# A change to a kernel

A Trainium2 kernel in Tile. Each change is traced through the code before it is run; then its result is given, and at the end why.

## The inputs

From the reference program:

~~~python
kernel_name = 'mk_prb_d1_jaxref_r4_0970cb'
_drawn_inputs = setup_inputs
def setup_inputs(seed: int=0):
    np.random.seed(seed)
    _w = jnp.asarray
    def _L0_attn_setup():
        import jax, jax.numpy as jnp
        import numpy as np
        B, L, D = (2, 512, 256)
        H, HD = (16, 64)
        LD = 64
        key = jax.random.key(seed)
        ks = jax.random.split(key, 6)
        s = lambda fan_in: 1.0 / np.sqrt(fan_in)
        x_bld = jax.random.normal(ks[0], (B, L, D), dtype=jnp.float32)
        Wq = jax.random.normal(ks[1], (D, H, HD), dtype=jnp.float32) * s(D)
        Wkv_down = jax.random.normal(ks[2], (D, LD), dtype=jnp.float32) * s(D)
        Wk_up = jax.random.normal(ks[3], (LD, H, HD), dtype=jnp.float32) * s(LD)
        Wv_up = jax.random.normal(ks[4], (LD, H, HD), dtype=jnp.float32) * s(LD)
        Wout = jax.random.normal(ks[5], (H, HD, D), dtype=jnp.float32) * s(H * HD)
        return {'x_bld': x_bld, 'Wq': Wq, 'Wkv_down': Wkv_down, 'Wk_up': Wk_up, 'Wv_up': Wv_up, 'Wout': Wout}
    _L0_attn_in = _L0_attn_setup()
    def _L0_ffn_setup():
        import jax, jax.numpy as jnp
        import numpy as np
        D_MODEL = 256
        key = jax.random.key(seed)
        k_x, k_w, k_a1, k_a2 = jax.random.split(key, 4)
        x = jax.random.normal(k_x, (4, 512, D_MODEL), dtype=jnp.float32)
        weight = jax.random.normal(k_w, (D_MODEL, D_MODEL), dtype=jnp.float32) * 0.02
        aux_weight1 = jax.random.normal(k_a1, (D_MODEL, D_MODEL), dtype=jnp.float32) * 0.02
        aux_weight2 = jax.random.normal(k_a2, (D_MODEL, D_MODEL), dtype=jnp.float32) * 0.02
        bias = jnp.zeros((D_MODEL,), dtype=jnp.float32)
        return {'x': x, 'weight': weight, 'aux_weight1': aux_weight1, 'aux_weight2': aux_weight2, 'bias': bias}
    _L0_ffn_in = _L0_ffn_setup()
    _d = {'L0_attn_x_bld': _L0_attn_in['x_bld'], 'L0_attn_Wq': _L0_attn_in['Wq'], 'L0_attn_Wkv_down': _L0_attn_in['Wkv_down'], 'L0_attn_Wk_up': _L0_attn_in['Wk_up'], 'L0_attn_Wv_up': _L0_attn_in['Wv_up'], 'L0_attn_Wout': _L0_attn_in['Wout'], 'L0_ffn_weight': _L0_ffn_in['weight'], 'L0_ffn_aux_weight1': _L0_ffn_in['aux_weight1'], 'L0_ffn_aux_weight2': _L0_ffn_in['aux_weight2'], 'L0_ffn_bias': _L0_ffn_in['bias']}
    _x0 = _d['L0_attn_x_bld']
    _d['L0_attn_x_bld'] = jax.random.normal(jax.random.fold_in(jax.random.key(seed), 1), (8, 1024, 256), dtype=_x0.dtype)
    del _x0
    return _d
def setup_inputs(seed=0):
    import zlib
    import numpy as np
    out = dict(_drawn_inputs(seed))
    spreads = {'L0_ffn_bias': (0.0, 0.1)}
    factors = {}
    for name, (base, spread) in spreads.items():
        noise = np.random.default_rng([zlib.crc32(name.encode()), seed]).standard_normal(out[name].shape)
        drawn = base * np.exp(spread * noise) if base else spread * noise
        out[name] = jnp.asarray(drawn.astype(out[name].dtype))
    for name, factor in factors.items():
        out[name] = (out[name] * factor).astype(out[name].dtype)
    return out
~~~

## The kernel

This version passes the check below. Parts that the changes do not touch are left out, as marked.

~~~python
import math
from contextlib import ExitStack, nullcontext
import concourse.bass as bass
import concourse.tile as tile
from concourse import mybir
from concourse.masks import make_identity
from concourse._compat import with_exitstack
F32 = mybir.dt.float32
FR = mybir.dt.float32r
F16 = mybir.dt.float16
BF = mybir.dt.bfloat16
I32 = mybir.dt.int32
AF = mybir.ActivationFunctionType
ALU = mybir.AluOpType
AX = mybir.AxisListType
PSUM = bass.MemoryType.PSUM
EPS = 1e-5
POOL_LO = 0.95
HI_DVE = 256
MAN = []
XPB = 2
AB = 2
SB = 2
PB = 4
HB = 4
TB = 4
YB = 2
QB = 2
NM = 4
YN = 4
YTB = 2
MOVE = "sync"
TU = (7.5, 14.5)
# ... lines 34 to 39 stand in the diff
VSC = 64.0
@with_exitstack
def kernel_body(
    ctx: ExitStack,
    tc: tile.TileContext,
    x: bass.AP,
    wq: bass.AP,
    wdown: bass.AP,
    wkup: bass.AP,
    wvup: bass.AP,
    wout: bass.AP,
    fw: bass.AP,
    fa1: bass.AP,
    fa2: bass.AP,
    fbias: bass.AP,
    out: bass.AP,
):
    nc = tc.nc
    B, L, D = x.shape
    H = wq.shape[1]
    NP = H // 2
    NQ, NY = min(NM, NP), min(YN, NP)
    NG = NP // NY
    NB = L // 128
    NT = L // 512
    assert D == 256 and wq.shape[2] == 64 and wdown.shape[1] == 64
    const = ctx.enter_context(tc.tile_pool(name="const", bufs=1))
    ident = const.tile([128, 128], F32, name="ident")
    make_identity(nc, ident)
    mask = const.tile([128, 1024], BF, name="mask")
    nc.gpsimd.memset(mask, 0.0)
    nc.gpsimd.affine_select(
        out=mask[:, 896:1024],
        in_=mask[:, 896:1024],
        pattern=[[-1, 128]],
        compare_op=ALU.is_ge,
        fill=-3.0e38,
        base=0,
        channel_multiplier=1,
    )
    GH = const.tile([128, 2, NP, 128], F16, name="GH")
    GL = const.tile([128, 2, NP, 128], F16, name="GL")
    VOH = const.tile([128, NP, 256], F16, name="VOH")
    VOL = const.tile([128, NP, 256], F16, name="VOL")
    WDH = const.tile([128, 2, 128], F16, name="WDH")
    WDL = const.tile([128, 2, 128], F16, name="WDL")
    W3H = const.tile([128, 2, 256], F16, name="W3H")
    W3L = const.tile([128, 2, 256], F16, name="W3L")
    BI = const.tile([2, 256], FR, name="BI")
    ON2 = const.tile([2, 128], FR, name="ON2")
    nc.gpsimd.memset(ON2.bitcast(F32), 1.0)
    IT = const.tile([128, 1], F32, name="IT")
    IS = const.tile([128, 1], F32, name="IS")
    T8 = const.tile([128, 1], F32, name="T8")
    OM = const.tile([128, 1], F32, name="OM")
    TS = const.tile([128, 1], F32, name="TS")
# ... lines 96 to 131 stand in the diff
        )
        yield
        nc.vector.tensor_scalar(
            r.bitcast(I32), r.bitcast(I32), -1, 0x5F3759DF, ALU.mult, ALU.add
        )
        nc.vector.tensor_scalar(v, v, -0.5, None, ALU.mult)
        yield
        for _ in range(3):
            nc.vector.tensor_tensor(w, r, r, ALU.mult)
            yield
            nc.vector.tensor_tensor(w, w, v, ALU.mult)
            yield
            nc.vector.scalar_tensor_tensor(r, w, 1.5, r, ALU.add, ALU.mult)
            yield
        nc.vector.tensor_scalar(r, r, XSC, None, ALU.mult)
# ... lines 147 to 161 stand in the diff
            yield
        xhl = sp.tile([128, 2, 4, 256], F16, tag="xhl", name="xhl", bufs=1)
        XN[b, T] = xp.tile([128, 2, 4, 2, 128], F16, tag="xN", name="xN")
        nc.scalar.copy(xhl[:, 0, :, :], xn)
        yield
        nc.vector.tensor_tensor(xhl[:, 1, :, :], xn, xhl[:, 0, :, :], ALU.subtract)
        nc.sync.dma_start(
            XN[b, T].rearrange("p s k a t -> p (s k a) t"),
            xhl.rearrange("p s k d -> p (s k d)"),
# ... lines 171 to 234 stand in the diff
                pt[:, a * 128 : (a + 1) * 128],
                wd[:, a, :, :].rearrange("p r c -> p (r c)"),
                ident,
# ... lines 238 to 251 stand in the diff
        nc.vector.tensor_tensor(di, di, eG[:, 2:3], ALU.subtract)
        nc.vector.tensor_scalar(di, di, 1, None, ALU.arith_shift_right)
        nc.vector.tensor_scalar(di, di, -(1 << 23), None, ALU.bitwise_and)
# ... lines 255 to 369 stand in the diff
            CKL[b] = xp.tile([64, L], F16, tag="ckl", name="ckl")
            VV[b] = xp.tile([128, NB, 130], F16, tag="vv", name="vv")
            nc.gpsimd.memset(VV[b], 1.0)
        ckh, ckl, vv = CKH[b], CKL[b], VV[b]
        xH, xL = XN[b, T][:, 0, :, :, :], XN[b, T][:, 1, :, :, :]
        cs = slice(T * 512, (T + 1) * 512)
        ps = ps_x.tile([128, 4, 128], F32, tag="px", name="psc")
        n = 0
        for w_, x_ in ((WDH, xH), (WDH, xL), (WDL, xH)):
            for a in range(2):
                nc.tensor.matmul(
                    ps, w_[:, a, :], x_[:, :, a, :], start=(n == 0), stop=(n == 5)
                )
                n += 1
        pf = ps.rearrange("p k t -> p (k t)")
        nc.scalar.activation(ckh[:, cs], pf, AF.Identity, scale=IT)
        nc.vector.scalar_tensor_tensor(
            ckl[:, cs], pf[0:64, :], IT[0:64, :], ckh[0:64, cs], ALU.mult, ALU.subtract
        )
        yield
        vt = sp.tile([128, 512], F16, tag="vt", name="vt", bufs=1)
        nc.scalar.activation(vt, pf, AF.Identity, scale=IS)
        nc.vector.scalar_tensor_tensor(
            vt[64:128, :], pf[64:128, :], IS[64:128, :], vt[64:128, :], ALU.mult, ALU.subtract
        )
        v2 = sp.tile([128, 4, 2, 64], F16, tag="v2", name="v2", bufs=1)
        nc.sync.dma_start(v2.rearrange("p j t c -> p j (t c)"), vt, transpose=True)
        yield
        yield
        nc.vector.tensor_copy(
            vv[:, T * 4 : T * 4 + 4, :].rearrange("p j (t c) -> p j t c", c=65)[:, :, :, 0:64],
            v2,
        )
    def ffn(b, T, ii):
        xH, xL = XN[b, T][:, 0, :, :, :], XN[b, T][:, 1, :, :, :]
        ps = ps_x.tile([128, 256], F32, tag="px", name="psf")
        n = 0
        for x_, w_ in ((xH, W3H), (xL, W3H), (xH, W3L)):
            for a in range(2):
                nc.tensor.matmul(
                    ps, x_[:, ii, a, :], w_[:, a, :], start=(n == 0), stop=False
                )
                n += 1
        nc.tensor.matmul(ps, ON2, BI, start=False, stop=True)
        th = sp.tile([128, 256], F32, tag="th", name="th", bufs=2)
        nc.scalar.activation(th, ps, AF.Tanh, scale=TS)
        xs = xb[b][:, T * 4 + ii, :]
        nc.gpsimd.tensor_tensor(xs, xs, th, ALU.add)
    def proj_q(b, T, p):
        xH, xL = XN[b, T][:, 0, :, :, :], XN[b, T][:, 1, :, :, :]
        g = p // NQ
        if p % NQ == 0:
            QX[b, T, g] = [
                hp.tile([128, NQ, 512], F16, tag=f"q{i}", name=f"q{i}", bufs=QB)
                for i in range(3)
            ]
        q0, q1, qt = QX[b, T, g]
        ps = ps_x.tile([128, 4, 128], F32, tag="px", name="psq")
        n = 0
        for w_, x_ in ((GH, xH), (GH, xL), (GL, xH)):
            for a in range(2):
                nc.tensor.matmul(
                    ps, w_[:, a, p, :], x_[:, :, a, :], start=(n == 0), stop=(n == 5)
                )
                n += 1
        split(q0[:, p % NQ, :], qt[:, p % NQ, :], ps.rearrange("p k t -> p (k t)"), T8)
        if p % NQ == NQ - 1:
            getattr(nc, MOVE).dma_start(q1[0:64, :, :], q0[64:128, :, :])
            getattr(nc, MOVE).dma_start(q1[64:128, :, :], qt[64:128, :, :])
            getattr(nc, MOVE).dma_start(q0[64:128, :, :], qt[0:64, :, :])
        yield
    GROUPS = (
        [(((0, 0), (1, 128), (2, 384), (3, 768)), ((3, 2), (1, 0)))],
        [
            (((4, 0), (7, 640)), ((4,), (7,))),
            (((5, 0), (6, 768)), ((5,), (6,))),
        ],
    )
    class Group:
        pass
    def scores(unit, h, gi):
        b, T, p = unit
        q = QX[b, T, p // NQ][h]
# ... lines 453 to 456 left out
        k.width = sum((i + 1) * 128 for i, _ in pieces)
        k.P = pp.tile([128, 1664], F32, tag="P", name="P", bufs=PB)
        for ti, tl in enumerate(tiles):
            ps = ps_s.tile([128, 1024], F32, tag="ps", name="pss")
            nm = sp.tile([128, 2], F32, tag="nm", name="nm", bufs=8)
            for a, i in enumerate(tl):
                n = (i + 1) * 128
                qs = slice((i % 4) * 128, (i % 4 + 1) * 128)
                v = ps[:, a * 512 : a * 512 + n]
                for c in range(0, n, 512):
                    e = min(c + 512, n)
                    nc.tensor.matmul(
                        v[:, c:e], q[:, p % NQ, qs], CKH[b][:, c:e], start=True, stop=False
                    )
                    nc.tensor.matmul(
                        v[:, c:e], q[0:64, p % NQ, qs], CKL[b][:, c:e], start=False, stop=True
                    )
            for a, i in enumerate(tl):
                n = (i + 1) * 128
                v = ps[:, a * 512 : a * 512 + n]
                nc.vector.tensor_tensor_reduce(
# ... lines 478 to 482 left out
                    op0=ALU.add,
# ... lines 484 to 488 left out
            yield ti, len(tiles)
        W = k.width
        hl = pp.tile([128, 2, 1664], F16, tag="hl", name="hl", bufs=HB)
        k.t = pp.tile([128, 26, 128], F16, tag="hlt", name="hlt", bufs=TB)
# ... lines 493 to 495 left out
        nc.scalar.copy(hi[:, :wh], k.P[:, :wh])
# ... lines 497 to 499 left out
        nc.gpsimd.tensor_tensor(lo[:, :wp_], k.P[:, :wp_], hi[:, :wp_], ALU.subtract)
        if wp_ < W:
            nc.vector.tensor_tensor(lo[:, wp_:], k.P[:, wp_:W], hi[:, wp_:], ALU.subtract)
# ... lines 503 to 505 left out
        fifo.append(k)
    accs = {}
    fifo = []
    todo = []
    def weighted(k, i, o):
        b, T, p = k.unit
        vv = VV[b]
        key = (k.unit, k.h)
        if key not in accs:
            accs[key] = [ps_a.tile([128, 4, 66], F32, tag="acc", name="acc"), 0]
        rec = accs[key]
        acc = rec[0]
        ii = i % 4
        for j in range(i + 1):
            hi = k.t[:, o // 128 + j, :]
            lo = k.t[:, k.nb + o // 128 + j, :]
            f = rec[1] == 0
            rec[1] += 1
            l = rec[1] == 16 * T + 10
            nc.tensor.matmul(acc[:, ii, 0:65], hi, vv[:, j, 0:65], start=f, stop=False)
            nc.tensor.matmul(acc[:, ii, 0:64], hi, vv[:, j, 65:129], start=False, stop=False)
            nc.tensor.matmul(acc[:, ii, 0:65], lo, vv[:, j, 0:65], start=False, stop=l)
        if l:
            g = p // NY
            if (b, T, g) not in Y:
                Y[b, T, g] = hp.tile([128, 4, 2 * NY, 64], F32, tag="y", name="y", bufs=YB)
            rl = sp.tile([128, 4], F32, tag="rl", name="rl", bufs=2)
            nc.vector.reciprocal(rl, acc[:, :, 64])
            nc.vector.tensor_tensor(
                Y[b, T, g][:, :, 2 * (p % NY) + k.h, :],
                acc[:, :, 0:64],
                rl.unsqueeze(2).to_broadcast([128, 4, 64]),
                ALU.mult,
            )
            del accs[key]
            done[b, T, g] = done.get((b, T, g), 0) + 1
    def halve(b, T, g, ii, yt):
        yf = Y[b, T, g][:, ii, :, :].rearrange("p h c -> p (h c)")
        ps = ps_x.tile([128, NY, 128], F32, tag="px", name="psy")
        for k in range(NY):
            nc.tensor.transpose(ps[:, k, :], yf[:, k * 128 : (k + 1) * 128], ident)
        nc.scalar.copy(yt[:, 0, :, :], ps)
        nc.vector.tensor_tensor(yt[:, 1, :, :], ps, yt[:, 0, :, :], ALU.subtract)
    def posts(k):
        hidx, g = divmod(k, NG)
        b, T = halves[hidx]
        yts = []
        for step in range(5):
            if step < 4:
                yts.append(hp.tile([128, 2, NY, 128], F16, tag="yt", name="yt", bufs=YTB))
                halve(b, T, g, step, yts[-1])
                yield
            if step == 0:
                continue
            y0, i = yts[step - 1], T * 4 + step - 1
            po = ps_x.tile([128, 256], F32, tag="px", name="pso")
            n = 0
            for p in range(NY):
                for a, w_ in ((0, VOH), (0, VOL), (1, VOH)):
                    nc.tensor.matmul(
                        po,
                        y0[:, a, p, :],
                        w_[:, g * NY + p, :],
                        start=(n == 0),
                        stop=(n == 3 * NY - 1),
                    )
                    n += 1
            xs = xb[b][:, i, :]
            nc.vector.scalar_tensor_tensor(xs, po, OM, xs, ALU.mult, ALU.add)
            if hidx == len(halves) - 1 and g == NG - 1:
                nc.sync.dma_start(out[b, i * 128 : (i + 1) * 128, :], xs)
            yield
        if hidx < len(halves) - 1 and g == NG - 1:
            nc.sync.dma_start(
                out[b, T * 512 : (T + 1) * 512, :].rearrange("(k p) d -> p k d", p=128),
                xb[b][:, T * 4 : T * 4 + 4, :],
            )
    units = [(b, T, p) for b in range(B) for T in range(NT) for p in range(NP)]
    halves = [(b, T) for b in range(B) for T in range(NT)]
    NU = len(units)
    done = {}
# ... lines 587 to 598 stand in the diff
    for b_, T_, p_ in units:
        tu.append(tu[-1] + TU[T_])
    class Stream:
        def __init__(self, make, at, cost, need=None):
            self.make, self.at, self.cost, self.need = make, at, cost, need
            self.u, self.k, self.g, self.total = 0, 0, None, len(at) - 1
        def pos(self):
            u = self.u
            if u == self.total:
                return self.at[u]
            return self.at[u] + (self.at[u + 1] - self.at[u]) * min(0.999, self.k / self.cost(u))
        def to(self, target):
            while self.u < self.total and self.pos() < target - 1e-6:
                if self.g is None:
                    if self.need:
                        self.need(self.u)
                    self.g = self.make(self.u)
                try:
                    self.k += next(self.g) or 1
                except StopIteration:
                    self.g = None
                    self.u += 1
                    self.k = 0
    NPREP = lambda i: 14 + (NSTAT if halves[i][1] == 0 else 0)
# ... lines 623 to 633 stand in the diff
            todo.extend((k, i, o) for i, o in k.pieces)
        n = -(-len(todo) // (steps - step))
        for _ in range(n):
            weighted(*todo.pop(0))
    seqs = []
    sprep.to(1)
    ET = mybir.EngineType
    man = (
        tc.manual_schedule(engines={getattr(ET, e) for e in MAN}) if MAN else nullcontext()
    )
    with man:
# ... lines 645 to 653 stand in the diff
                for gi in range(ng):
                    for ti, nt in scores(units[u], h, gi):
# ... lines 656 to 663 stand in the diff
                            sprep.to(
                                hidx
                                + 1
                                + min(1.0, max(0.0, hf - PREP_FROM) / (PREP_BY - PREP_FROM))
                            )
                        products(ti, nt, LAG)
# ... lines 670 to 675 stand in the diff
    "L0_attn_Wq",
    "L0_attn_Wkv_down",
    "L0_attn_Wk_up",
    "L0_attn_Wv_up",
    "L0_attn_Wout",
    "L0_ffn_weight",
    "L0_ffn_aux_weight1",
    "L0_ffn_aux_weight2",
    "L0_ffn_bias",
]
_OUTS = [((8, 1024, 256), "float32")]
def kernel(**inputs):
    import numpy as _np
    import concourse.bacc as _bacc
    import concourse.tile as _tile
    from concourse import mybir as _mybir
    from concourse.bass_utils import run_bass_kernel_spmd as _run
    nc = _bacc.Bacc("TRN2", target_bir_lowering=False, num_devices=1)
    arrays, args = {}, []
    for name in _INS:
        a = _np.ascontiguousarray(inputs[name])
        arrays[f"in_{name}_dram"] = a
        args.append(
            nc.dram_tensor(
                f"in_{name}_dram", a.shape, _mybir.dt.from_np(a.dtype), kind="ExternalInput"
            ).ap()
        )
    for i, (shape, dtype) in enumerate(_OUTS):
        dt = _mybir.dt.from_np(_np.dtype(dtype))
        args.append(nc.dram_tensor(f"out_{i}_dram", shape, dt, kind="ExternalOutput").ap())
    with _tile.TileContext(nc, schedule_with_timeline_sim=True) as tc:
        kernel_body(tc, *args)
    r = _run(nc, [arrays], core_ids=[0])
    got = tuple(r.results[0][f"out_{i}_dram"] for i in range(len(_OUTS)))
    return got[0]
~~~

## The check

Each version is built for the chip and then run in the instruction-level simulator with its race detector on. The run must end, and the outputs must be finite and agree with the reference within bounds. A version can fail by a data race, a semaphore race, a deadlock, NaN or inf, wrong values, a read of memory that it has not written, or a refusal by the build. The simulator fills memory that was never written with NaN and refuses most reads of bytes that still belong to an earlier tile. Tile gives a tile its slot at its first write; tiles of one tag take their slots in the order in which the code first writes them, while other ready work may be reordered; a deadlock over slots is found when the kernel is built. The race detector takes semaphore waits and drains, with what follows from them, as order. Queue order serves between TensorE's matmuls and transposes, except in the row-tile case below; on another engine it does not order a compute instruction's write after an earlier compute instruction's read, whatever the distance. It also counts as data races, when nothing orders them, two engines on one PSUM bank and 32-partition quadrant, reads included; two matmuls from different row tiles of one tiling mode into one bank and quadrant; and two Pool instructions in which different Q7 cores both read or both write the same 16 partitions, the cores being counted from each operand's start partition. A wait on an engine's compute instruction covers its earlier compute instructions. Most reads of SBUF or PSUM bytes last written under another tensor's name are refused, padding included.

## Change 1, to the kernel above

~~~diff
--- before.py
+++ after.py
@@ -34,6 +34,7 @@
 AHEAD_Q = 40.0
 LAG = 4
 POST_BY = 0.6
+REST_BY = 3.0
 PREP_FROM = 0.05
 PREP_BY = 0.45
 XSC = 256.0
@@ -96,36 +97,56 @@
     def split(hi, lo, src, scale):
         nc.scalar.activation(hi, src, AF.Identity, scale=scale)
         nc.vector.scalar_tensor_tensor(lo, src, scale, hi, ALU.mult, ALU.subtract)
+    ones16 = const.tile([16, 128], F32, name="ones16")
+    nc.gpsimd.memset(ones16, 1.0)
+    def col(name, n=1, dt=F32):
+        return const.tile([128, n], dt, name=name)
+    def mag(dst, src):
+        nc.vector.tensor_reduce(dst, src, AX.X, ALU.max, apply_absolute_value=True)
+    def powers(m, n, name):
+        t = col(f"{name}t", n)
+        nc.vector.tensor_scalar(t, m, 2.0 ** -40, 2.0 ** 40, ALU.max, ALU.min)
+        e = col(f"{name}e", n, I32)
+        nc.vector.tensor_scalar(e, t.bitcast(I32), 0x7F800000, None, ALU.bitwise_and)
+        iv = col(f"{name}i", n)
+        nc.vector.tensor_scalar(iv.bitcast(I32), e, -1, 254 << 23, ALU.mult, ALU.add)
+        return e.bitcast(F32), e, iv
+    def times(dst, a_, b_, c_):
+        nc.vector.tensor_scalar(dst, a_, b_, c_, ALU.mult, ALU.mult)
+    def blocks_of_two(bd, pk):
+        nc.scalar.copy(bd[0:64, 0:64], pk[0:64, :])
+        nc.vector.tensor_copy(bd[64:128, 64:128], pk[64:128, :])
+        return bd
     xp = ctx.enter_context(tc.tile_pool(name="xp", bufs=2))
     sp = ctx.enter_context(tc.tile_pool(name="sp", bufs=4))
     ps_x = ctx.enter_context(tc.tile_pool(name="ps_x", bufs=XPB, space=PSUM))
     xb, xn_s, CKH, CKL, VV, XN, QX, Y = {}, {}, {}, {}, {}, {}, {}, {}
-    def stats(b):
+    def load(b):
         t = xp.tile([128, NB, 256], F32, tag="x", name="xb")
         xb[b] = t
+        nh = NB // 2
         for h in range(2):
-            nh = NB // 2
             nc.sync.dma_start(
                 t[:, h * nh : (h + 1) * nh, :],
                 x[b, h * nh * 128 : (h + 1) * nh * 128, :].rearrange(
                     "(n p) d -> p n d", p=128
                 ),
             )
-        for _ in range(4):
-            yield
+    def stats(b, i0, n):
+        t = xb[b]
         st = sp.tile([128, NB, 6], F32, tag="bst", name="st", bufs=2)
-        mv = sp.tile([128, NB, 2], F32, tag="mv", name="mv", bufs=2)
-        for i in range(NB):
-            nc.vector.bn_stats(st[:, i, :], t[:, i, :])
-            yield
-        for i in range(NB):
+        mv = sp.tile([128, NB, 2], F32, tag="mv", name="mv", bufs=3)
+        for i in range(n):
+            nc.vector.bn_stats(st[:, i, :], t[:, i0 + i, :])
+            yield
+        for i in range(n):
             nc.vector.bn_aggr(mv[:, i, :], st[:, i, :])
         yield
-        v = sp.tile([128, NB], F32, tag="v", name="v", bufs=2)
-        r = sp.tile([128, NB], F32, tag="r", name="r", bufs=2)
-        w = sp.tile([128, NB], F32, tag="w", name="w", bufs=2)
-        xn_s[b] = (mv, r)
-        nc.vector.tensor_scalar(v, mv[:, :, 1], EPS, None, ALU.add)
+        tl = lambda name: sp.tile([128, NB], F32, tag=name, name=name, bufs=3)[:, 0:n]
+        v, r, w = tl("v"), tl("r"), tl("w")
+        for i in range(n):
+            xn_s[b, i0 + i] = (mv[:, i, 0:1], r[:, i : i + 1])
+        nc.vector.tensor_scalar(v, mv[:, 0:n, 1], EPS, None, ALU.add)
         yield
         nc.vector.tensor_scalar(
             r.bitcast(I32), v.bitcast(I32), 1, None, ALU.arith_shift_right
@@ -147,15 +168,13 @@
         yield
     NSTAT = 4 + NB + 1 + 3 + 10
     def prep_x(b, T):
-        mv, r = xn_s[b]
         xn = sp.tile([128, 4, 256], F32, tag="xn", name="xn", bufs=1)
         for k in range(4):
             i = T * 4 + k
             nc.vector.tensor_scalar(
                 xn[:, k, :],
                 xb[b][:, i, :],
-                mv[:, i, 0:1],
-                r[:, i : i + 1],
+                *xn_s[b, i],
                 ALU.subtract,
                 ALU.mult,
             )
@@ -171,64 +190,64 @@
             transpose=True,
         )
         yield
-    for _ in stats(0):
-        pass
-    for _ in prep_x(0, 0):
-        pass
     with tc.tile_pool(name="wst", bufs=1) as ws, tc.tile_pool(
         name="wrot", bufs=3
     ) as wr, tc.tile_pool(name="wps", bufs=8 - XPB, space=PSUM) as wp:
         wd = ws.tile([128, 2, 2, 64], F32, name="wd")
         wqs = ws.tile([128, 2, H * 64], F32, name="wqs")
         wks = ws.tile([128, H * 64], F32, name="wks")
-        wvs = ws.tile([64, H * 64], F32, name="wvs")
-        wos = ws.tile([128, NP, 256], F32, name="wos")
-        fws = ws.tile([128, 2, 256], F32, name="fws")
-        a1s = ws.tile([128, 2, 256], F32, name="a1s")
-        a2s = ws.tile([128, 2, 256], F32, name="a2s")
-        bs = ws.tile([1, 256], F32, name="bs")
         for r in range(2):
             nc.scalar.dma_start(wd[:, :, r, :], wdown.rearrange("(a p) c -> p a c", p=128))
         for a in range(2):
             nc.scalar.dma_start(
                 wqs[:, a, :], wq[a * 128 : (a + 1) * 128].rearrange("p h k -> p (h k)")
             )
+        xb[0] = xp.tile([128, NB, 256], F32, tag="x", name="xb")
+        nh = NB // 2
+        load_half = lambda h: nc.sync.dma_start(
+            xb[0][:, h * nh : (h + 1) * nh, :],
+            x[0, h * nh * 128 : (h + 1) * nh * 128, :].rearrange("(n p) d -> p n d", p=128),
+        )
+        load_half(0)
         for r in range(2):
             nc.sync.dma_start(
                 wks[r * 64 : r * 64 + 64, :], wkup.rearrange("c h k -> c (h k)")
             )
-        nc.sync.dma_start(wvs, wvup.rearrange("c h k -> c (h k)"))
-        nc.sync.dma_start(wos, wout.rearrange("(p h) k o -> (h k) p o", h=2))
-        nc.scalar.dma_start(fws, fw.rearrange("(a p) d -> p a d", p=128))
-        nc.scalar.dma_start(a1s, fa1.rearrange("(a p) d -> p a d", p=128))
-        nc.scalar.dma_start(a2s, fa2.rearrange("(a p) d -> p a d", p=128))
-        nc.sync.dma_start(bs, fbias.rearrange("(a d) -> a d", a=1))
-        ones16 = ws.tile([16, 128], F32, name="ones16")
-        nc.gpsimd.memset(ones16, 1.0)
-        def col(name, n=1, dt=F32):
-            return ws.tile([128, n], dt, name=name)
-        def mag(dst, src):
-            nc.vector.tensor_reduce(dst, src, AX.X, ALU.max, apply_absolute_value=True)
-        def over_partitions(m, n, name):
-            p1 = wp.tile([16, 128], F32, tag="wp", name=f"{name}p1")
+        load_half(1)
+        for _ in stats(0, 0, nh):
+            pass
+        for _ in prep_x(0, 0):
+            pass
+        def over_partitions(m, n, name, pool=wp, tag="wp"):
+            p1 = pool.tile([16, 128], F32, tag=tag, name=f"{name}p1")
             nc.tensor.transpose(p1[0:n, :], m, ident)
-            m1 = ws.tile([16, 1], F32, name=f"{name}m1")
+            m1 = const.tile([16, 1], F32, name=f"{name}m1")
             nc.vector.tensor_reduce(m1[0:n, :], p1[0:n, :], AX.X, ALU.max)
-            dg = ws.tile([16, 16], F32, name=f"{name}dg")
+            dg = const.tile([16, 16], F32, name=f"{name}dg")
             nc.vector.tensor_scalar(dg[0:n, 0:n], ident[0:n, 0:n], m1[0:n, :], None, ALU.mult)
-            p2 = wp.tile([128, 16], F32, tag="wp", name=f"{name}p2")
+            p2 = pool.tile([128, 16], F32, tag=tag, name=f"{name}p2")
             nc.tensor.matmul(p2[:, 0:n], ones16[0:n, :], dg[0:n, 0:n], start=True, stop=True)
             return p2[:, 0:n]
-        def powers(m, n, name):
-            t = col(f"{name}t", n)
-            nc.vector.tensor_scalar(t, m, 2.0 ** -40, 2.0 ** 40, ALU.max, ALU.min)
-            e = col(f"{name}e", n, I32)
-            nc.vector.tensor_scalar(e, t.bitcast(I32), 0x7F800000, None, ALU.bitwise_and)
-            iv = col(f"{name}i", n)
-            nc.vector.tensor_scalar(iv.bitcast(I32), e, -1, 254 << 23, ALU.mult, ALU.add)
-            return e.bitcast(F32), e, iv
-        def times(dst, a_, b_, c_):
-            nc.vector.tensor_scalar(dst, a_, b_, c_, ALU.mult, ALU.mult)
+        bdk = [ws.tile([128, 128], F32, name=f"bdk{i}") for i in range(4)]
+        for t in bdk:
+            nc.gpsimd.memset(t, 0.0)
+        def stage(p):
+            cs = slice(p * 128, (p + 1) * 128)
+            pq = wp.tile([128, 256], F32, tag="wp", name="pq")
+            for a in range(2):
+                nc.tensor.transpose(pq[:, a * 128 : (a + 1) * 128], wqs[:, a, cs], ident)
+            wqt = wr.tile([128, 256], F32, name="wqt")
+            nc.scalar.copy(wqt, pq)
+            pk = wp.tile([128, 64], F32, tag="wp", name="pk")
+            nc.tensor.transpose(pk, wks[0:64, cs], ident[:64, :64])
+            return wqt, blocks_of_two(bdk[p % 4], pk)
+        def product(p, wqt, bk):
+            pg = wp.tile([128, 2, 128], F32, tag="wp", name="pg")
+            for a in range(2):
+                nc.tensor.matmul(
+                    pg[:, a, :], wqt[:, a * 128 : (a + 1) * 128], bk, start=True, stop=True
+                )
+            return pg
         pt = wp.tile([128, 256], F32, tag="wp", name="pt")
         for a in range(2):
             nc.tensor.transpose(
@@ -238,14 +257,19 @@
             )
         m3 = col("m3", 3)
         mag(m3[:, 0:1], pt)
-        mag(m3[:, 1:2], wks)
         mq2 = col("mq2", 2)
         for a in range(2):
             mag(mq2[:, a : a + 1], wqs[:, a, :])
+        mag(m3[:, 1:2], wks)
         nc.vector.tensor_reduce(m3[:, 2:3], mq2, AX.X, ALU.max)
         g3 = over_partitions(m3, 3, "g3")
+        staged = [stage(0)]
         sc, ec, ic = powers(m3[:, 0:2], 2, "pc")
         sG, eG, iG = powers(g3, 3, "pg")
+        wds, gs = col("wds"), col("gs")
+        times(gs, iG[:, 1:2], iG[:, 2:3], 2.0 ** 7)
+        nc.vector.tensor_scalar(wds, iG[:, 0:1], 2.0 ** 13, None, ALU.mult)
+        split(WDH, WDL, wd.rearrange("p a r c -> p a (r c)"), wds)
         di = col("di", 1, I32)
         nc.vector.tensor_tensor(di, ec[:, 0:1], ec[:, 1:2], ALU.subtract)
         nc.vector.tensor_scalar(di, di, 127 << 23, None, ALU.add)
@@ -255,115 +279,105 @@
         tau, itau = col("tau"), col("itau")
         nc.vector.tensor_scalar(tau.bitcast(I32), di, 127 << 23, None, ALU.add)
         nc.vector.tensor_scalar(itau.bitcast(I32), di, -1, 127 << 23, ALU.mult, ALU.add)
-        wds, gs = col("wds"), col("gs")
-        nc.vector.tensor_scalar(wds, iG[:, 0:1], 2.0 ** 13, None, ALU.mult)
-        times(gs, iG[:, 1:2], iG[:, 2:3], 2.0 ** 7)
         times(IT, sG[:, 0:1], itau, 2.0 ** -13 / XSC)
         times(IS, sG[:, 0:1], ic[:, 0:1], 2.0 ** -13 / XSC * VSC)
         times(T8, sG[:, 1:2], sG[:, 2:3], 2.0 ** -7 / XSC / 8.0)
         nc.vector.tensor_scalar(T8, T8, tau, None, ALU.mult)
-        split(WDH, WDL, wd.rearrange("p a r c -> p a (r c)"), wds)
-        bdk = [ws.tile([128, 128], F32, name=f"bdk{i}") for i in range(4)]
-        bdv = [ws.tile([128, 128], F32, name=f"bdv{i}") for i in range(4)]
-        for t in bdk + bdv:
-            nc.gpsimd.memset(t, 0.0)
-        def blocks_of_two(bd, pk):
-            nc.scalar.copy(bd[0:64, 0:64], pk[0:64, :])
-            nc.vector.tensor_copy(bd[64:128, 64:128], pk[64:128, :])
-            return bd
-        def stage_t(p):
-            cs = slice(p * 128, (p + 1) * 128)
-            pq = wp.tile([128, 256], F32, tag="wp", name="pq")
-            for a in range(2):
-                nc.tensor.transpose(pq[:, a * 128 : (a + 1) * 128], wqs[:, a, cs], ident)
-            wqt = wr.tile([128, 256], F32, name="wqt")
-            nc.scalar.copy(wqt, pq)
-            pk = wp.tile([128, 64], F32, tag="wp", name="pk")
-            nc.tensor.transpose(pk, wks[0:64, cs], ident[:64, :64])
-            return wqt, blocks_of_two(bdk[p % 4], pk)
-        def stage_m(p, wqt, bk):
-            pg = wp.tile([128, 2, 128], F32, tag="wp", name="pg")
-            for a in range(2):
-                nc.tensor.matmul(
-                    pg[:, a, :], wqt[:, a * 128 : (a + 1) * 128], bk, start=True, stop=True
-                )
-            split(GH[:, :, p, :], GL[:, :, p, :], pg, gs)
-        staged = [stage_t(0)]
         for p in range(NP):
             if p + 1 < NP:
-                staged.append(stage_t(p + 1))
-            stage_m(p, *staged[p])
-        wvc = ws.tile([64, H * 64], F32, name="wvc")
-        nc.vector.tensor_scalar(wvc, wvs, sc[0:64, 0:1], 1.0 / VSC, ALU.mult, ALU.mult)
+                staged.append(stage(p + 1))
+            split(GH[:, :, p, :], GL[:, :, p, :], product(p, *staged[p]), gs)
+    hp = ctx.enter_context(tc.tile_pool(name="hp", bufs=2))
+    pp = ctx.enter_context(tc.tile_pool(name="pp", bufs=4))
+    ps_s = ctx.enter_context(tc.tile_pool(name="ps_s", bufs=SB, space=PSUM))
+    ps_a = ctx.enter_context(tc.tile_pool(name="ps_a", bufs=AB, space=PSUM))
+    wrest = ctx.enter_context(tc.tile_pool(name="wrest", bufs=1))
+    fws = wrest.tile([128, 2, 256], F32, name="fws")
+    a1s = wrest.tile([128, 2, 256], F32, name="a1s")
+    a2s = wrest.tile([128, 2, 256], F32, name="a2s")
+    bs = wrest.tile([1, 256], F32, name="bs")
+    bdv = [wrest.tile([128, 128], F32, name=f"bdv{i}") for i in range(2)]
+    for t in bdv:
+        nc.gpsimd.memset(t, 0.0)
+    wst = xp.tile([128, NB, 256], F32, tag="x", name="wst")
+    wvs = wst[0:64, 0 : H // 4, :].rearrange("p a c -> p (a c)")
+    wtt, t1 = wst[:, 4:6, :], wst[:, 6:8, :]
+    wos = hp.tile([128, NP, 256], F32, tag="y", name="wos", bufs=YB)
+    nc.sync.dma_start(wvs, wvup.rearrange("c h k -> c (h k)"))
+    nc.sync.dma_start(wos, wout.rearrange("(p h) k o -> (h k) p o", h=2))
+    nc.scalar.dma_start(fws, fw.rearrange("(a p) d -> p a d", p=128))
+    nc.scalar.dma_start(a1s, fa1.rearrange("(a p) d -> p a d", p=128))
+    nc.scalar.dma_start(a2s, fa2.rearrange("(a p) d -> p a d", p=128))
+    nc.sync.dma_start(bs, fbias.rearrange("(a d) -> a d", a=1))
+    def px(shape, name):
+        return ps_x.tile(shape, F32, tag="px", name=name)
+    def weights():
+        nc.vector.tensor_scalar(wvs, wvs, sc[0:64, 0:1], 1.0 / VSC, ALU.mult, ALU.mult)
+        yield
         m2 = col("m2", 2)
         nc.gpsimd.memset(m2, 0.0)
-        mag(m2[0:64, 0:1], wvc)
-        mag(m2[:, 1:2], wos.rearrange("p a o -> p (a o)"))
-        sV, eV, iV = powers(over_partitions(m2, 2, "g2"), 2, "pv")
+        mag(m2[0:64, 0:1], wvs)
+        yield
+        mw = col("mw", 2)
+        for g in range(2):
+            mag(mw[:, g : g + 1], wos[:, g * NP // 2 : (g + 1) * NP // 2, :].rearrange("p a o -> p (a o)"))
+            yield
+        nc.vector.tensor_reduce(m2[:, 1:2], mw, AX.X, ALU.max)
+        sV, eV, iV = powers(over_partitions(m2, 2, "g2", ps_x, "px"), 2, "pv")
         vos = col("vos")
         times(vos, iV[:, 0:1], iV[:, 1:2], 2.0 ** 7)
         times(OM, sV[:, 0:1], sV[:, 1:2], 2.0 ** -7)
-        def stage_v(p):
-            pk = wp.tile([128, 64], F32, tag="wp", name="pk")
-            nc.tensor.transpose(pk, wvc[:, p * 128 : (p + 1) * 128], ident[:64, :64])
-            return blocks_of_two(bdv[p % 4], pk)
-        staged = [stage_v(0)]
+        yield
         for p in range(NP):
-            if p + 1 < NP:
-                staged.append(stage_v(p + 1))
-            pv = wp.tile([128, 256], F32, tag="wp", name="pv")
-            nc.tensor.matmul(pv, staged[p], wos[:, p, :], start=True, stop=True)
+            pk = px([128, 64], "pk")
+            nc.tensor.transpose(pk, wvs[:, p * 128 : (p + 1) * 128], ident[:64, :64])
+            bd = blocks_of_two(bdv[p % 2], pk)
+            yield
+            pv = px([128, 256], "pv")
+            nc.tensor.matmul(pv, bd, wos[:, p, :], start=True, stop=True)
             split(VOH[:, p, :], VOL[:, p, :], pv, vos)
-        wtt = ws.tile([128, 2, 256], F32, name="wtt")
-        t1 = ws.tile([128, 2, 256], F32, name="t1")
-        w3 = ws.tile([128, 2, 256], F32, name="w3")
+            yield
         for a in range(2):
-            pw = wp.tile([128, 256], F32, tag="wp", name="pw")
+            pw = px([128, 256], "pw")
             for c in range(2):
                 nc.tensor.transpose(
                     pw[:, c * 128 : (c + 1) * 128], fws[:, c, a * 128 : (a + 1) * 128], ident
                 )
             nc.scalar.copy(wtt[:, a, :], pw)
-        for e in range(2):
-            p1 = wp.tile([128, 256], F32, tag="wp", name="p1")
-            for a in range(2):
-                nc.tensor.matmul(
-                    p1,
-                    a1s[:, a, e * 128 : (e + 1) * 128],
-                    wtt[:, a, :],
-                    start=(a == 0),
-                    stop=(a == 1),
-                )
-            nc.scalar.copy(t1[:, e, :], p1)
-        for c in range(2):
-            p3 = wp.tile([128, 256], F32, tag="wp", name="p3")
+        yield
+        for lhs, rhs, dst, name in ((a1s, wtt, t1, "p1"), (t1, a2s, wtt, "p3")):
             for e in range(2):
-                nc.tensor.matmul(
-                    p3,
-                    t1[:, e, c * 128 : (c + 1) * 128],
-                    a2s[:, e, :],
-                    start=(e == 0),
-                    stop=(e == 1),
-                )
-            nc.scalar.copy(w3[:, c, :], p3)
+                ps = px([128, 256], name)
+                for a in range(2):
+                    nc.tensor.matmul(
+                        ps,
+                        lhs[:, a, e * 128 : (e + 1) * 128],
+                        rhs[:, a, :],
+                        start=(a == 0),
+                        stop=(a == 1),
+                    )
+                nc.scalar.copy(dst[:, e, :], ps)
+            yield
         m1 = col("m1")
-        mag(m1, w3.rearrange("p a f -> p (a f)"))
-        sW, eW, iW = powers(over_partitions(m1, 1, "g1"), 1, "pw")
+        mag(m1, wtt.rearrange("p a f -> p (a f)"))
+        yield
+        sW, eW, iW = powers(over_partitions(m1, 1, "g1", ps_x, "px"), 1, "pw")
         w3s = col("w3s")
         nc.vector.tensor_scalar(w3s, iW, 2.0 ** 13, None, ALU.mult)
         nc.vector.tensor_scalar(TS, sW, 2.0 ** -13 / XSC, None, ALU.mult)
-        split(W3H, W3L, w3, w3s)
-        bsc = ws.tile([1, 256], F32, name="bsc")
-        times(bsc, bs, iW[0:1, :], 2.0 ** 13 * XSC)
-        bhl = ws.tile([1, 2, 256], FR, name="bhl")
-        nc.scalar.copy(bhl[:, 0, :], bsc)
-        nc.vector.tensor_tensor(bhl[:, 1, :], bsc, bhl[:, 0, :].bitcast(F32), ALU.subtract)
+        split(W3H, W3L, wtt, w3s)
+        yield
+        times(bs, bs, iW[0:1, :], 2.0 ** 13 * XSC)
+        bhl = const.tile([1, 2, 256], FR, name="bhl")
+        nc.scalar.copy(bhl[:, 0, :], bs)
+        nc.vector.tensor_tensor(bhl[:, 1, :], bs, bhl[:, 0, :].bitcast(F32), ALU.subtract)
         for r in range(2):
             nc.sync.dma_start(BI[r : r + 1, :].bitcast(F32), bhl[:, r, :].bitcast(F32))
-    hp = ctx.enter_context(tc.tile_pool(name="hp", bufs=2))
-    pp = ctx.enter_context(tc.tile_pool(name="pp", bufs=4))
-    ps_s = ctx.enter_context(tc.tile_pool(name="ps_s", bufs=SB, space=PSUM))
-    ps_a = ctx.enter_context(tc.tile_pool(name="ps_a", bufs=AB, space=PSUM))
+        yield
+        for ii in range(4):
+            ffn(0, 0, ii)
+            yield
+    NREST = 5 + 2 * NP + 1 + 2 + 1 + 1 + 1 + 4
     def prep_c(b, T):
         if T == 0:
             CKH[b] = xp.tile([128, L], F16, tag="ckh", name="ckh")
@@ -587,12 +601,19 @@
     def prep(hidx):
         b, T = halves[hidx]
         if T == 0 and b:
-            yield from stats(b)
+            load(b)
+            for _ in range(4):
+                yield
+            yield from stats(b, 0, NB)
+        if hidx == 1:
+            yield from stats(0, NB // 2, NB // 2)
         if hidx:
             yield from prep_x(b, T)
         yield from prep_c(b, T)
         yield
-        for ii in range(4):
+        if hidx:
+            srest.to(1.0)
+        for ii in range(4 if hidx else 0):
             ffn(b, T, ii)
             yield
     tu = [0.0]
@@ -623,11 +644,13 @@
     NPOST = 8
     sprep = Stream(prep, list(range(len(halves) + 1)), NPREP)
     tq = [tu[u // NQ * NQ] - AHEAD_Q - (NQ - 1 - u % NQ) * TU[units[u][1]] for u in range(NU)]
+    tq[0:NQ] = [tu[u] - 4.0 for u in range(NQ)]
     tq.append(tu[NU])
     for u in range(NU - 1, -1, -1):
         tq[u] = min(tq[u], tq[u + 1])
     sq = Stream(lambda u: proj_q(*units[u]), tq, lambda u: 1, lambda u: sprep.to(u // NP + 1))
     spost = Stream(posts, list(range(len(halves) * NG + 1)), lambda i: NPOST)
+    srest = Stream(lambda u: weights(), [0, 1], lambda u: NREST)
     def products(step, steps, lag):
         while fifo and (lag < 0 or fifo[0].seq <= len(seqs) - lag):
             k = fifo.pop(0)
@@ -645,9 +668,8 @@
         for u in range(NU):
             hidx, p = divmod(u, NP)
             T = units[u][1]
-            sq.to(tq[u // NQ * NQ + NQ] if u // NQ * NQ + NQ <= NU else tq[NU])
-            while sq.u < u // NQ * NQ + NQ:
-                sq.to(tq[sq.u] + 1.0)
+            while sq.u < (u // NQ * NQ + NQ if u >= NQ else u + 1):
+                sq.to(tq[sq.u + 1] + 1e-3)
             ng = len(GROUPS[T])
             s = 0
             for h in range(2):
@@ -656,8 +678,11 @@
                         s += 1
                         f = s / (2 * ng * nt)
                         sq.to(tu[u] + (tu[u + 1] - tu[u]) * f)
+                        srest.to(min(1.0, (u + f) / REST_BY))
                         hf = (p + f) / NP
                         gy = u // NY
+                        if gy:
+                            srest.to(1.0)
                         if gy and done.get(halves[(gy - 1) // NG] + ((gy - 1) % NG,), 0) == 2 * NY:
                             spost.to(gy - 1 + min(1.0, (u % NY + f) / NY / POST_BY))
                         if hidx + 1 < len(halves):
@@ -670,6 +695,7 @@
                     seqs.append(0)
                     fifo[-1].seq = len(seqs)
         products(0, 1, -1)
+        srest.to(1.0)
         spost.to(len(halves) * NG)
 _INS = [
     "L0_attn_x_bld",
~~~

### Trace

1. The diff, hunk by hunk.
 - `REST_BY = 3.0` is a new pacing constant.
 - `ones16`, `col`, `mag`, `powers`, `times` and `blocks_of_two` move out; small tiles go from `ws` to `const`.
 - `stats` splits into `load(b)` and `stats(b, i0, n)`; `mv`, `v`, `r`, `w` get 3 buffers; `xn_s` is keyed `(b, i)`.
 - `prep_x` unpacks `*xn_s[b, i]`.
 - The setup block keeps only the G and WD work; `x[0]` is loaded in halves there.
 - The V, out and FFN weight work becomes the generator `weights()`. It uses pool `wrest`, a `wst` tile in tag `x`, `wos` in tag `y`, and PSUM tag `px`.
 - `prep` runs `stats(0, 4, 4)` at `hidx == 1`, drains `srest`, and skips `ffn` at `hidx == 0`.
 - `tq[0:NQ]`, the projection loop, `srest.to` calls and a tail `srest.to(1.0)` change pacing.

2. Statistics. With NB = 8, `nh` = 4. The first call writes `mv[:, 0..3, :]` and columns 0..3 of `r`; its keys are (0,0)..(0,3), which `prep_x(0, 0)` reads. The second, `stats(0, 4, 4)`, stores local indices 0..3 under keys (0,4)..(0,7) and runs before `prep_x(0, 1)`. `mv[:, 0:n, 1]` has n columns and `v` is sliced `[:, 0:n]`, so no unwritten column is read. Later batches use n = 8. For `b >= 1`, one set of statistics lives until `prep_x(b, 1)`, and three buffers cover that. Does `ffn(0, 0)` disturb the late statistics? It writes only rows 0..3 of `xb[0]`; the statistics read rows 4..7. Closed.

3. Setup. `over_partitions(m3, 3, "g3")` uses the `wp` default; `ones16` is memset earlier. `gs` and `wds` are set after `powers(g3, ...)` and before their `split`s. `staged = [stage(0)]` runs ahead, then p = 0..7 each multiply p, and p = 0..6 stage p+1 first. `bdk[p % 4]` is zeroed before `stage(0)`. `sc` now sits in `const`, so reading it after `ws` closes is sound.

4. Projection order is the first serious suspicion. `proj_q` fills `q1` and the final `q0[64:128]` only at `if p % NQ == NQ - 1`, yet the new loop asks merely for `u + 1` when u < 4. Can scores of unit 0 be emitted before the moves?
 With `TU = (7.5, 14.5)`, tu = 0, 7.5, 15, 22.5, 30 and so on. The new values are -4, 3.5, 11, 18.5. But tq[4] = 30 - 40 - 3*7.5 = -32.5, and `tq[u] = min(tq[u], tq[u + 1])` drags tq[0..3] down to -32.5.
 At u = 0 the target is tq[1] + 0.001 = -32.499. Units 0, 1, 2, 3 all sit at -32.5 and complete, moves included; unit 4 takes one step, to about -25. The group is whole before `scores`. For u >= 4 the old group condition remains. Closed by the backward minimum.

5. What follows in the first score step? `sq.to` gets a positive target, while tq[8] = 60 - 40 - 43.5 = -23.5, so unit 8 starts. Its `need` calls `sprep.to(2)`, hence `prep(1)`, hence `srest.to(1.0)`. The whole of `weights()` is therefore emitted here, before `proj_q(8)` claims `px`.
 Unit 8 needs the third `q0` tile with QB = 2 and waits for scores 0..3, which need no `px` slot. Its `psq` and the next may hold both `px` slots meanwhile, but no weight instruction queues behind them. No cycle forms. Generator re-entry? `weights` calls no stream, so neither generator is resumed inside itself.

6. Tag `x`, two slots: `xb[0]`, then `wst`, then `xb[1]` at `prep(2)`. `prep(1)` has already drained `srest`, so every accessor of `wst` precedes `load(1)`. Tag `y`: `wos` is 8*256*4 = 8192 bytes, and a Y tile is 4*8*64*4 = 8192. `Y[0,0,0]` takes the other slot; `Y[0,0,1]` needs `wos` released, whose last reader is the p = 7 `pv` matmul, emitted at u = 0. Posts are reached only for `gy` >= 1, after `srest.to(1.0)`, so VOH, VOL and OM are written. Closed.

7. Values in `weights()`. `wvs` is 64 by 4*256 = 1024 columns, matching H*64; rows 4:6 and 6:8 for `wtt` and `t1` do not overlap it. `bdv` keeps zero off-diagonal blocks with only two tiles; each reuse rewrites the same diagonal blocks after the matmul. The first FFN product reads `wtt` into `t1`; only then does the second overwrite `wtt` from `t1` and `a2s`, both halves of `t1` being complete. The index pattern equals the removed loops. `m2` is memset whole, so rows 64..127 of column 0 are zero; the two maxima in `mw` cover all eight slabs of `wos`. `bs` is scaled at exact overlap, then split into `bhl`. BI, W3H, W3L and TS precede the four `ffn(0, 0, ii)` calls. XN[0, 0] is replaced only by XN[1, 0], in `prep(2)`. Closed.

8. PSUM. Each new `px` tile fits one bank: `pv`, `pw`, `p1` and `p3` take 1 KiB. No yield leaves an unread `px` tile, and the two reductions read `p2` through `powers` at once. XPB 2 plus scores 4 plus acc 2 makes 8 banks. In `blocks_of_two`, ScalarE reads partitions 0..63 and VectorE 64..127: different quadrants, which the Trainium skill's PSUM page says do not collide. GpSimd touches no PSUM.

9. SBUF, bytes per partition.
 - `const`: 23712 before, plus `ones16` 512, `bhl` 2048, small tiles 768 + 96 + 192; 27328.
 - `xp`: 16384 + 8192 + 4096 + 4096 + 4160 = 36928.
 - `sp`: 12288 + 384 + 192 + 288 + 256 + 64 = 13472.
 - `hp`: 24576 + 16384 + 4096 = 45056.
 - `pp`: 3 * 26624 = 79872.
 - `wrest`: 6144 + 1024 + 1024 = 8192.
 The sum is 210848. The Trainium skill's SBUF page gives about 208 KiB usable, so about 2,000 bytes remain. The few left-out lines in `scores` could hide a tile, though none is referred to by the printed lines. It fits, narrowly.

10. Order across engines. `wst` goes from DVE, ACT and PE readers to a DMA write, and `wos` from PE readers to DVE writes; both are tile dependencies with generated waits. All new Pool memsets start at partition 0, so cores map alike. No unordered pair shows.

11. Forecast: a pass. The riskiest new access is the score read of `q1` under the weaker `u + 1` condition; `tq[u] = min(tq[u], tq[u + 1])` closes it. The residual doubt is the SBUF margin of about 2,000 bytes.

Verdict before the run: it passes the check (chance of passing: 82 in 100).

### Result

The version passed the check.

## Why change 1 passed

A near version read memory that it had not written, or went out of bounds:

~~~text
RuntimeError: Attempt to read data for sbuf tensor W3H_74 (id: 14) accessed memory that's uninitialized
~~~

From that version to this one:

~~~diff
--- before.py
+++ after.py
@@ -612,4 +612,6 @@
         yield from prep_c(b, T)
         yield
+        if hidx:
+            srest.to(1.0)
         for ii in range(4 if hidx else 0):
             ffn(b, T, ii)
~~~

The easiest break is FFN reading its combined weights before they exist. W3H, W3L and TS are now written inside `weights()`, whose own pace is spread by `srest.to(min(1.0, (u + f) / REST_BY))`. Meanwhile projection runs far ahead: tq[8] is -23.5, so in the first score step `sq.to` reaches unit 8. Its `need` calls `sprep.to(2)`, which runs `prep(1)` to its end, ffn(0, 1) included. That `sq.to` stands before the paced `srest.to` of the same step, so `weights()` has not been started by any other call.

The line that keeps order is `if hidx:` with `srest.to(1.0)` in `prep`, ahead of its `ffn` loop. It emits all of `weights()` first, through `split(W3H, W3L, wtt, w3s)` and the BI transfers. For `hidx` 0 the loop is empty, and ffn(0, 0) runs at the end of `weights()` itself.

The near version lacks exactly those two lines, and its message names W3H_74 as uninitialized. The message names the tensor, not the reading instruction; the ffn(0, 1) matmul `x_[:, ii, a, :], w_[:, a, :]` is the likely reader by the order above. The deciding rule, that most reads of never-written SBUF are refused, comes from the check and the message; the order comes from the code.

On a chip. No chip run of this version is shown, and a pass in the simulator leaves that open.

The trace in hindsight. The forecast was right. Step 5 decided it: it followed unit 8 through `sprep.to(2)` and `prep(1)` to `srest.to(1.0)`, though it used that line to order `px` slots. Step 7 placed W3H before "the four `ffn(0, 0, ii)` calls" and left out ffn(0, 1), the read that the near version exposes; step 11 ranked the `q1` read as riskiest instead.

Recounted: tq[4] is 30 - 40 - 22.5 = -32.5, tq[8] is 60 - 40 - 43.5 = -23.5, and the SBUF sum is 210848, leaving about 2,000 bytes. The result settles the space doubt and the slot-cycle doubt for the build. Step 9 noted left-out lines in `scores`; the verdict did not rest on them.

To carry over. When one-time weight setup becomes a paced generator, trace every look-ahead path that can emit a consumer, such as a projection that pulls in the next half's preparation, and find the line that drains the generator before that consumer's first read.
